# A change to a kernel

A Trainium2 kernel in Tile for eight cores. Each change is traced through the code before it is run; then its result is given, and at the end why.

## The inputs

From the reference program:

~~~python
kernel_name = 'mk_adaln_d1_jaxref_r8_ef8d47'
~~~

The reference program's inputs, by name, type and shape, before any split over the cores:

~~~text
L0_attn_x: bfloat16 [16, 256, 128]
L0_attn_inW_f: bfloat16 [512, 128]
L0_attn_convW_f: bfloat16 [256, 1, 4]
L0_attn_convB_f: bfloat16 [256]
L0_attn_xpW_f: bfloat16 [40, 256]
L0_attn_dtW_f: bfloat16 [256, 8]
L0_attn_dtB_f: bfloat16 [256]
L0_attn_Alog_f: bfloat16 [256, 16]
L0_attn_Dp_f: bfloat16 [256]
L0_attn_outW_f: bfloat16 [128, 256]
L0_attn_inW_b: bfloat16 [512, 128]
L0_attn_convW_b: bfloat16 [256, 1, 4]
L0_attn_convB_b: bfloat16 [256]
L0_attn_xpW_b: bfloat16 [40, 256]
L0_attn_dtW_b: bfloat16 [256, 8]
L0_attn_dtB_b: bfloat16 [256]
L0_attn_Alog_b: bfloat16 [256, 16]
L0_attn_Dp_b: bfloat16 [256]
L0_attn_outW_b: bfloat16 [128, 256]
L0_ffn_router_w: bfloat16 [8, 128]
L0_ffn_w1: bfloat16 [8, 128, 256]
L0_ffn_w2: bfloat16 [8, 256, 128]
L0_c: bfloat16 [16, 128]
L0_wmod: bfloat16 [128, 768]
~~~

## The kernel

This version passes the check below.

~~~python
from concourse import mybir
import concourse.bass as bass
AF = mybir.ActivationFunctionType
ALU = mybir.AluOpType
BF = mybir.dt.bfloat16
F32 = mybir.dt.float32
U32 = mybir.dt.uint32
def input_shard_spec():
    ax = ("core_a", "core_b", "hbm")
    return {"L0_attn_x": (ax, None, None), "L0_c": (ax, None)}
def kernel(tc, ins, outs):
    nc = tc.nc
    I = {k[3:]: v for k, v in ins.items()}
    out = outs[0]
    S = ("f", "b")
    W = lambda name, s: I[f"attn_{name}_{s}"]
    with tc.sbuf_pool(name="const", bufs=1) as cp, \
            tc.sbuf_pool(name="work", bufs=1) as wp, \
            tc.tile_pool(name="scratch", bufs=1, space=bass.MemoryType.DRAM) as dp, \
            tc.tile_pool(name="psum", bufs=2, space=bass.MemoryType.PSUM) as pp:
        def big(name):
            return pp.tile([128, 1024], F32, name=name, tag="big")
        def acc(name):
            return pp.tile([128, 512], F32, name=name, tag="acc")
        def misc(name):
            return pp.tile([128, 512], F32, name=name, tag="misc")
        def k1(shape, dt, name):
            return wp.tile(shape, dt, name=name, tag="k1", bufs=14)
        with tc.manual_schedule():
            body(nc, tc, I, S, W, out, cp, wp, dp, big, acc, misc, k1)
def body(nc, tc, I, S, W, out, cp, wp, dp, big, acc, misc, k1):
    crow = cp.tile([2, 128], BF, name="crow")
    rowsA = cp.tile([4, 128], BF, name="rowsA")
    rowsB = cp.tile([8, 128], BF, name="rowsB")
    x_sb = cp.tile([128, 4, 128], BF, name="x_sb")
    cw = cp.tile([128, 4, 4], BF, name="cw")
    wmod = cp.tile([128, 768], BF, name="wmod")
    al = cp.tile([128, 4, 16], BF, name="al")
    w1 = cp.tile([128, 8, 256], BF, name="w1")
    w2 = cp.tile([128, 16, 128], BF, name="w2")
    rw = cp.tile([8, 128], BF, name="rw")
    inw, xpn, dtn, own = {}, {}, {}, {}
    for s in S:
        inw[s] = k1([128, 4, 128], BF, f"inw_{s}")
        xpn[s] = cp.tile([40, 256], BF, name=f"xpn_{s}")
        dtn[s] = cp.tile([128, 2, 8], BF, name=f"dtn_{s}")
        own[s] = cp.tile([128, 256], BF, name=f"own_{s}")
    def ld_cw(eng, i):
        eng.dma_start(out=cw[:, 2 * i:2 * i + 2, :],
                      in_=W("convW", S[i])[:, :, :].rearrange("(c p) o k -> p c (o k)", p=128))
    def ld_row(eng, t, r, ap):
        eng.dma_start(out=t[r:r + 2, :], in_=ap.rearrange("(c p) -> c p", c=2))
    def ld_inw(s):
        nc.sync.dma_start(out=inw[s][:], in_=W("inW", s)[:, :].rearrange("(c p) d -> p c d", p=128))
    def ld_small(i):
        s = S[i]
        nc.sync.dma_start(out=xpn[s][:], in_=W("xpW", s)[:, :])
        nc.sync.dma_start(out=dtn[s][:], in_=W("dtW", s)[:, :].rearrange("(c p) r -> p c r", p=128))
        nc.sync.dma_start(out=al[:, 2 * i:2 * i + 2, :], in_=W("Alog", s)[:, :].rearrange("(c p) n -> p c n", p=128))
    nc.sync.dma_start(out=x_sb[:].rearrange("p (b j) d -> p b (j d)", b=2),
                      in_=I["attn_x"][:, :, :].rearrange("b (p j) d -> p b (j d)", j=2))
    nc.sync.dma_start(out=crow[:], in_=I["c"][:, :])
    ld_cw(nc.sync, 0)
    ld_inw("f")
    nc.sync.dma_start(out=wmod[:], in_=I["wmod"][:, :])
    ld_small(0)
    ld_inw("b")
    ld_cw(nc.sync, 1)
    ld_small(1)
    for r, (nm, s) in enumerate((("convB", "b"), ("dtB", "b"), ("Dp", "f"), ("Dp", "b"))):
        ld_row(nc.sync, rowsB, 2 * r, W(nm, s)[:])
    for s in S:
        nc.sync.dma_start(out=own[s][:], in_=W("outW", s)[:, :])
    nc.sync.dma_start(out=rw[:], in_=I["ffn_router_w"][:, :])
    ones = cp.tile([128, 128], F32, name="ones")
    nc.vector.memset(ones[:], 1.0)
    ident = cp.tile([128, 128], BF, name="ident")
    identf = cp.tile([128, 128], F32, name="identf")
    for t in (ident, identf):
        nc.gpsimd.affine_select(t[:], ones[:], pattern=[[1, 128]], compare_op=ALU.is_equal,
                                fill=0.0, base=0, channel_multiplier=-1)
    ld_row(nc.gpsimd, rowsA, 0, W("convB", "f")[:])
    ld_row(nc.gpsimd, rowsA, 2, W("dtB", "f")[:])
    warm = cp.tile([128, 512], BF, name="warm")
    nc.vector.memset(warm[:], 0.0)
    hpad = cp.tile([128, 2, 262], BF, name="hpad")
    nc.vector.memset(hpad[:, :, 0:3], 0.0)
    nc.vector.memset(hpad[:, :, 259:262], 0.0)
    nhalf = cp.tile([128, 4], F32, name="nhalf")
    nc.vector.memset(nhalf[:], -0.5)
    xpT, dtT = {}, {}
    for s in S:
        xpT[s] = cp.tile([128, 2, 48], BF, name=f"xpT_{s}")
        dtT[s] = cp.tile([8, 256], BF, name=f"dtT_{s}")
        nc.vector.memset(xpT[s][:, :, 24:32], 0.0)
    pw = big("ps_warm")
    psm = pw[:, 512:536]
    def warmup(n, w=512):
        for _ in range(n):
            nc.tensor.matmul(pw[:, 0:w], lhsT=warm[:, 0:128], rhs=warm[:, 0:w], start=True, stop=True)
    warmup(5)
    diagc = {0: None, 1: None}
    for i in range(2):
        diagc[i] = wp.tile([128, 2, 4, 128], BF, name=f"diagc{i}", tag="k2", bufs=2)
    def mk_diagc(i, cs):
        for c in cs:
            nc.gpsimd.affine_select(diagc[i][:, c, :, :], cw[:, 2 * i + c, :].unsqueeze(2).to_broadcast([128, 4, 128]),
                                    pattern=[[0, 4], [1, 128]], compare_op=ALU.is_equal,
                                    fill=0.0, base=0, channel_multiplier=-1)
    csil = cp.tile([128, 2], F32, name="csil")
    ps = misc("ps_c")
    nc.tensor.matmul(ps[:, 0:2], lhsT=crow[:], rhs=ident[0:2, 0:2], start=True, stop=True)
    nc.scalar.activation(csil[:], ps[:, 0:2], AF.Silu)
    cwf = cp.tile([128, 4], F32, name="cwf")
    mk_diagc(0, (0,))
    st = wp.tile([128, 4, 6], F32, name="st")
    mv = wp.tile([128, 4, 2], F32, name="mv")
    ve = wp.tile([128, 4], F32, name="ve")
    rstd = wp.tile([128, 4], F32, name="rstd")
    cs3 = cp.tile([128, 3, 2], BF, name="cs3")
    cr = wp.tile([128, 2, 2], F32, name="cr")
    xh = wp.tile([128, 4, 128], BF, name="xh")
    def stat(j):
        nc.vector.bn_stats(st[:, j, :], x_sb[:, j, :])
    def aggr(j):
        nc.vector.bn_aggr(mv[:, j, :], st[:, j, :])
    def rstd_b(b):
        sl = slice(2 * b, 2 * b + 2)
        nc.vector.tensor_scalar_add(ve[:, sl], mv[:, sl, 1], 1e-5)
        nc.gpsimd.tensor_tensor(rstd[:, sl], ve[:, sl], nhalf[:, 0:2], ALU.pow)
    def ln_x(q):
        nc.vector.tensor_scalar(xh[:, q, :], x_sb[:, q, :], mv[:, q, 0:1], rstd[:, q:q + 1], ALU.subtract, ALU.mult)
    stat(0)
    stat(1)
    aggr(0)
    nc.vector.tensor_copy(cwf[:], cw[:, 1, :])
    for k in range(4):
        nc.scalar.activation(diagc[0][:, 1, k, :], ident[:], AF.Copy, scale=cwf[:, k:k + 1])
    aggr(1)
    nc.vector.tensor_copy(cs3[:, 0, :], csil[:])
    rstd_b(0)
    nc.vector.tensor_sub(cr[:, 0, :], csil[:], cs3[:, 0, :])
    stat(2)
    nc.vector.tensor_copy(cs3[:, 1, :], cr[:, 0, :])
    stat(3)
    nc.vector.tensor_sub(cr[:, 1, :], cr[:, 0, :], cs3[:, 1, :])
    aggr(2)
    nc.vector.tensor_copy(cs3[:, 2, :], cr[:, 1, :])
    ln_x(0)
    ln_x(1)
    aggr(3)
    rstd_b(1)
    mk_diagc(1, (0, 1))
    mod = cp.tile([128, 12], F32, name="mod")
    sc1 = cp.tile([128, 4], F32, name="sc1")
    sa = lambda b: mod[:, b:b + 1]
    sb = lambda b: mod[:, 6 + b:7 + b]
    def mod_mm(js):
        for j in js:
            for k in range(3):
                nc.tensor.matmul(psm[:, 2 * j:2 * j + 2], lhsT=wmod[:, 128 * j:128 * j + 128], rhs=cs3[:, k, :],
                                 start=(k == 0), stop=(k == 2))
    cxw, zw = {}, {}
    for s in S:
        cxw[s] = cp.tile([128, 2, 4, 128], BF, name=f"cxw_{s}")
        zw[s] = cp.tile([128, 256], BF, name=f"zw_{s}")
    def prep_conv(i, c, eng):
        s = S[i]
        ps = acc("ps_cx")
        nc.tensor.matmul(ps[:], lhsT=inw[s][:, c, :], rhs=diagc[i][:, c, :, :].rearrange("p k e -> p (k e)"),
                         start=True, stop=True)
        eng(cxw[s][:, c, :, :].rearrange("p k e -> p (k e)"), ps[:])
    def prep_z(s, eng, pool):
        ps = pool("ps_zw")
        for c in range(2):
            nc.tensor.matmul(ps[:, 128 * c:128 * c + 128], lhsT=inw[s][:, 2 + c, :], rhs=ident[:],
                             start=True, stop=True)
        eng(zw[s][:], ps[:, 0:256])
    def prep_small(i, eng, pool):
        s = S[i]
        ps = pool("ps_xp")
        for c in range(2):
            nc.tensor.matmul(ps[:, 40 * c:40 * c + 40], lhsT=xpn[s][:, 128 * c:128 * c + 128],
                             rhs=ident[0:40, 0:40], start=True, stop=True)
        for c in range(2):
            nc.tensor.matmul(ps[0:8, 128 + 128 * c:256 + 128 * c], lhsT=dtn[s][:, c, :], rhs=ident[:],
                             start=True, stop=True)
        pv = ps[:, 0:80].rearrange("p (c e) -> p c e", c=2)
        eng(xpT[s][:, :, 0:24], pv[:, :, 0:24])
        eng(xpT[s][:, :, 32:48], pv[:, :, 24:40])
        eng(dtT[s][:], ps[0:8, 128:384])
    def ln_T(b, ps):
        for j in range(2):
            nc.tensor.matmul(ps[:, 128 * j:128 * j + 128], lhsT=xh[:, 2 * b + j, :], rhs=ident[:], start=True, stop=True)
    def ln_h(b, ps):
        nc.vector.tensor_scalar(hpad[:, b, 3:259].rearrange("p (t j) -> p j t", j=2),
                                ps[:, 0:256].rearrange("p (j t) -> p j t", j=2),
                                sc1[:, b:b + 1], sa(b), ALU.mult, ALU.add)
    vecA = cp.tile([128, 4], F32, name="vecA")
    vecB = cp.tile([128, 8], F32, name="vecB")
    convB = lambda i, c: vecA[:, c:c + 1] if i == 0 else vecB[:, c:c + 1]
    dtB = lambda i, c: vecA[:, 2 + c:3 + c] if i == 0 else vecB[:, 2 + c:3 + c]
    Dp = lambda i, c: vecB[:, 4 + 2 * i + c:5 + 2 * i + c]
    warmup(2)
    prep_conv(0, 0, nc.scalar.copy)
    warmup(1)
    mod_mm((0, 1))
    ps0 = misc("ps_xT")
    ln_T(0, ps0)
    nc.vector.tensor_scalar_add(sc1[:, 0:2], psm[:, 2:4], 1.0)
    nc.vector.tensor_copy(mod[:, 0:2], psm[:, 0:2])
    ln_h(0, ps0)
    prep_conv(0, 1, nc.scalar.copy)
    psr = misc("ps_rowsA")
    nc.tensor.matmul(psr[:, 0:4], lhsT=rowsA[:], rhs=ident[0:4, 0:4], start=True, stop=True)
    nc.scalar.copy(vecA[:], psr[:, 0:4])
    warmup(1, 256)
    ln_x(2)
    ln_x(3)
    u, sz, delta, duT, dtt, dB, cbc, ct, Bt = {}, {}, {}, {}, {}, {}, {}, {}, {}
    for s in S:
        for c in range(2):
            u[s, c] = cp.tile([128, 512], BF, name=f"u_{s}{c}")
            delta[s, c] = cp.tile([128, 512], F32, name=f"delta_{s}{c}")
            sz[s, c] = cp.tile([128, 512], BF, name=f"sz_{s}{c}")
        dtt[s] = cp.tile([8, 512], BF, name=f"dtt_{s}")
        ct[s] = cp.tile([48, 512], BF, name=f"ct_{s}")
        Bt[s] = cp.tile([128, 4, 16], BF, name=f"Bt_{s}")
    def bsl(bs):
        return slice(256 * bs[0], 256 * bs[-1] + 256)
    def u_mm(i, c, bs, ps):
        s = S[i]
        for n, b in enumerate(bs):
            for k in range(4):
                o = k if s == "f" else 6 - k
                nc.tensor.matmul(ps[:, 256 * n:256 * n + 256], lhsT=cxw[s][:, c, k, :], rhs=hpad[:, b, o:o + 256],
                                 start=(k == 0), stop=(k == 3))
    def u_silu(i, c, bs, ps):
        nc.scalar.activation(u[S[i], c][:, bsl(bs)], ps[:, 0:256 * len(bs)], AF.Silu, bias=convB(i, c))
    def z_mm(s, c, ps):
        nc.tensor.matmul(ps[:], lhsT=zw[s][:, 128 * c:128 * c + 128], rhs=hpad[:, :, 3:259], start=True, stop=True)
    def z_silu(s, c, ps):
        nc.scalar.activation(sz[s, c][:], ps[:], AF.Silu)
    def dc_mm(s, bs, ps):
        for c in range(2):
            nc.tensor.matmul(ps[0:48, 0:256 * len(bs)], lhsT=xpT[s][:, c, :], rhs=u[s, c][:, bsl(bs)],
                             start=(c == 0), stop=(c == 1))
    def dtt_cp(s, bs, ps, eng):
        eng(dtt[s][:, bsl(bs)], ps[0:8, 0:256 * len(bs)])
    def ct_cp(s, bs, ps):
        nc.vector.tensor_copy(ct[s][32:48, bsl(bs)], ps[32:48, 0:256 * len(bs)])
    def c_bcast(s, b, split):
        cd = dp.tile([16, 256], BF, name=f"cd_{s}{b}")
        nc.sync.dma_start(out=cd[:], in_=ct[s][32:48, 256 * b:256 * b + 256])
        cbc[s, b] = cp.tile([128, 16, 256], BF, name=f"cbc_{s}{b}", tag="cbc", bufs=3)
        n = 16 // split
        for g in range(split):
            nc.sync.dma_start(out=cbc[s, b][:, n * g:n * g + n, :],
                              in_=cd[n * g:n * g + n, :].unsqueeze(0).to_broadcast([128, n, 256]))
    def B_mm(s, bs, ps):
        for b in bs:
            for k in range(2):
                q = 2 * b + k
                for c in range(2):
                    nc.tensor.matmul(ps[:, 16 * q:16 * q + 16], lhsT=u[s, c][:, 128 * q:128 * q + 128],
                                     rhs=xpT[s][:, c, 8:24], start=(c == 0), stop=(c == 1))
    def B_cp(s, bs, ps):
        q = slice(2 * bs[0], 2 * bs[-1] + 2)
        nc.vector.tensor_copy(Bt[s][:, q, :].rearrange("p a n -> p (a n)"), ps[:, 16 * q.start:16 * q.stop])
    def B_diag(s, b, split):
        for k in range(2):
            dB[s, 2 * b + k] = cp.tile([128, 16, 128], BF, name=f"dB_{s}{2 * b + k}", tag="dB", bufs=6)
        n = 16 // split
        for g in range(split):
            for k in range(2):
                nc.gpsimd.affine_select(dB[s, 2 * b + k][:, n * g:n * g + n, :],
                                        Bt[s][:, 2 * b + k, n * g:n * g + n].unsqueeze(2).to_broadcast([128, n, 128]),
                                        pattern=[[0, n], [1, 128]], compare_op=ALU.is_equal,
                                        fill=0.0, base=0, channel_multiplier=-1)
    def dt_mm(s, c, bs, ps):
        nc.tensor.matmul(ps[:, 0:256 * len(bs)], lhsT=dtT[s][:, 128 * c:128 * c + 128], rhs=dtt[s][:, bsl(bs)],
                         start=True, stop=True)
    def sp_act(i, c, bs, ps):
        nc.scalar.activation(delta[S[i], c][:, bsl(bs)], ps[:, 0:256 * len(bs)], AF.Softplus, bias=dtB(i, c))
    def du_mul(s, b):
        r = []
        for c in range(2):
            d = wp.tile([128, 256], BF, name=f"du{c}", tag=f"du{c}", bufs=2)
            nc.vector.tensor_mul(d[:], delta[s, c][:, 256 * b:256 * b + 256], u[s, c][:, 256 * b:256 * b + 256])
            r.append(d)
        return r
    def du_T(s, b, du, eng, ps):
        duT[s, b] = cp.tile([128, 2, 256], BF, name=f"duT_{s}{b}")
        for c in range(2):
            for k in range(2):
                nc.tensor.matmul(ps[:, 256 * k + 128 * c:256 * k + 128 * c + 128],
                                 lhsT=du[c][:, 128 * k:128 * k + 128], rhs=ident[:], start=True, stop=True)
        eng(duT[s, b][:].rearrange("p a d -> p (a d)"), ps[:])
    A = cp.tile([128, 4, 16], F32, name="A")
    def mk_A(i):
        ea = wp.tile([128, 32], F32, name=f"ea{i}")
        nc.scalar.activation(ea[:], al[:, 2 * i:2 * i + 2, :].rearrange("p a n -> p (a n)"), AF.Exp)
        nc.scalar.activation(A[:, 2 * i:2 * i + 2, :].rearrange("p a n -> p (a n)"), ea[:], AF.Copy, scale=-1.0)
    vcopy = nc.vector.tensor_copy
    psu = big("ps_u")
    for c in range(2):
        u_mm(0, c, (0,), psu[:, 512 * c:512 * c + 512])
        u_silu(0, c, (0,), psu[:, 512 * c:512 * c + 512])
        if c == 0:
            ps1 = misc("ps_xT")
            ln_T(1, ps1)
            ln_h(1, ps1)
    prep_small(0, vcopy, misc)
    prep_z("f", vcopy, misc)
    for c in range(2):
        ps = acc("ps_u")
        u_mm(0, c, (1,), ps)
        u_silu(0, c, (1,), ps)
    psr = misc("ps_rowsB")
    nc.tensor.matmul(psr[:, 0:8], lhsT=rowsB[:], rhs=ident[0:8, 0:8], start=True, stop=True)
    vcopy(vecB[:], psr[:, 0:8])
    psd0 = misc("ps_dc")
    dc_mm("f", (0,), psd0)
    dtt_cp("f", (0,), psd0, vcopy)
    for c in range(2):
        ps = acc("ps_z")
        z_mm("f", c, ps)
        z_silu("f", c, ps)
    psb = misc("ps_B")
    B_mm("f", (0,), psb)
    B_cp("f", (0,), psb)
    B_diag("f", 0, 4)
    ct_cp("f", (0,), psd0)
    c_bcast("f", 0, 4)
    psc = big("ps_cxb")
    for c in range(2):
        nc.tensor.matmul(psc[:, 512 * c:512 * c + 512], lhsT=inw["b"][:, c, :],
                         rhs=diagc[1][:, c, :, :].rearrange("p k e -> p (k e)"), start=True, stop=True)
    psd1 = misc("ps_dc")
    dc_mm("f", (1,), psd1)
    dtt_cp("f", (1,), psd1, vcopy)
    spd = [acc("ps_dt"), acc("ps_dt")]
    for b in range(2):
        for c in range(2):
            nc.tensor.matmul(spd[c][:, 256 * b:256 * b + 256], lhsT=dtT["f"][:, 128 * c:128 * c + 128],
                             rhs=dtt["f"][:, 256 * b:256 * b + 256], start=True, stop=True)
            nc.scalar.activation(delta["f", c][:, 256 * b:256 * b + 256], spd[c][:, 256 * b:256 * b + 256],
                                 AF.Softplus, bias=dtB(0, c))
    mod_mm((2, 3, 4, 5))
    vcopy(mod[:, 2:12], psm[:, 2:12])
    for c in range(2):
        vcopy(cxw["b"][:, c, :, :].rearrange("p k e -> p (k e)"), psc[:, 512 * c:512 * c + 512])
    psb = misc("ps_B")
    B_mm("f", (1,), psb)
    B_cp("f", (1,), psb)
    ct_cp("f", (1,), psd1)
    c_bcast("f", 1, 1)
    nc.sync.dma_start(out=w1[:], in_=I["ffn_w1"][:, :, :].rearrange("e d f -> d e f"))
    nc.sync.dma_start(out=w2[:], in_=I["ffn_w2"][:, :, :].rearrange("e (c p) d -> p (e c) d", p=128))
    mk_A(0)
    warmup(3)
    du = du_mul("f", 0)
    du_T("f", 0, du, vcopy, misc("ps_duT"))
    du = du_mul("f", 1)
    groups = [(i, c, g) for i in range(2) for c in range(2) for g in range(4)]
    SEQ = [(0, 0), (1, 0), (0, 1), (2, 0), (1, 1), (3, 0), (2, 1), (4, 0), (3, 1), (5, 0), (6, 0), (4, 1), (7, 0)]
    SEQ += [(q, 0) for q in range(8, 16)] + [(q, 1) for q in (5, 6, 7)] + [(q, 1) for q in range(8, 16)]
    ON_DVE = {1, 10, 16, 20, 31}
    NOW = {20, 31}
    dA, pbs, hs, hcs, yps, yg = {}, {}, {}, {}, {}, {}
    dgD = cp.tile([128, 4, 128], BF, name="dgD")
    halves = []
    def exps(q, bs, ks=range(4)):
        i, c, g = groups[q]
        s = S[i]
        if (q, bs[0]) not in dA:
            if len(bs) == 2:
                t = wp.tile([128, 2, 4, 256], F32, name="dA", tag="dA", bufs=6)
            else:
                if not halves:
                    p = wp.tile([128, 2, 4, 256], F32, name="dA", tag="dA", bufs=6)
                    halves.extend([p[:, 0:1, :, :], p[:, 1:2, :, :]])
                t = halves.pop(0)
            rc = 0 if s == "f" else 255
            nc.vector.memset(t[:, :, :, rc:rc + 1], 0.0)
            for n, b in enumerate(bs):
                dA[q, b] = t[:, n, :, :]
            dA["t", q, bs[0]] = t
        t = dA["t", q, bs[0]]
        lo = 1 if s == "f" else 0
        src = delta[s, c][:].rearrange("p (b t) -> p b t", b=2)
        for k in ks:
            nc.scalar.activation(t[:, :, k, lo:lo + 255], src[:, bs[0]:bs[-1] + 1, lo:lo + 255], AF.Exp,
                                 scale=A[:, 2 * i + c, 4 * g + k:4 * g + k + 1])
    def dbu(k):
        q, b = SEQ[k]
        i, c, g = groups[q]
        s = S[i]
        pb = big("ps_dbu")
        pbs[k] = pb
        pv = pb[:].rearrange("p (n t) -> p n t", n=4)
        for h in range(2):
            for k_ in range(2):
                nc.tensor.matmul(pv[:, 2 * h:2 * h + 2, 128 * k_:128 * k_ + 128],
                                 lhsT=duT[s, b][:, k_, 128 * c:128 * c + 128],
                                 rhs=dB[s, 2 * b + k_][:, 4 * g + 2 * h:4 * g + 2 * h + 2, :], start=True, stop=True)
    def scan(k):
        q, b = SEQ[k]
        s = S[groups[q][0]]
        pb = pbs[k]
        h_ = wp.tile([128, 1024], BF, name="h_", tag="h_", bufs=3)
        hs[k] = h_
        a_ = dA[q, b].rearrange("p n t -> p (n t)")
        nsp = 4 if k in (0, 13) else 1
        for m in range(nsp):
            sl = slice(1024 // nsp * m, 1024 // nsp * (m + 1))
            if s == "f":
                nc.vector.tensor_tensor_scan(h_[:, sl], a_[:, sl], pb[:, sl], 0.0, ALU.mult, ALU.add)
            else:
                nc.vector.tensor_tensor_scan(h_[:, sl][:, ::-1], a_[:, sl][:, ::-1], pb[:, sl][:, ::-1], 0.0,
                                             ALU.mult, ALU.add)
    def hc(k):
        q, b = SEQ[k]
        i, c, g = groups[q]
        hcs[k] = wp.tile([128, 1024], BF, name="hc", tag="hc", bufs=4)
        eng = nc.vector if k in ON_DVE else nc.gpsimd
        eng.tensor_mul(hcs[k][:], hs[k][:], cbc[S[i], b][:, 4 * g:4 * g + 4, :].rearrange("p n t -> p (n t)"))
    def ysum(k):
        q, b = SEQ[k]
        i, c, g = groups[q]
        if g == 0:
            yps[b] = acc("ps_y")
            nc.tensor.matmul(yps[b][:, 0:256], lhsT=dgD[:, 2 * i + c, :], rhs=u[S[i], c][:, 256 * b:256 * b + 256],
                             start=True, stop=False)
        nc.tensor.matmul(yps[b][:, 0:256], lhsT=ident[:], rhs=warm[:, 0:256], start=False, stop=False)
        for m in range(4):
            nc.tensor.matmul(yps[b][:, 0:256], lhsT=ident[:], rhs=hcs[k][:, 256 * m:256 * m + 256],
                             start=False, stop=(g == 3 and m == 3))
    def ygate(k):
        q, b = SEQ[k]
        i, c, g = groups[q]
        if g == 3:
            yg[b, i, c] = wp.tile([128, 256], BF, name=f"yg{b}{i}{c}")
            nc.vector.tensor_mul(yg[b, i, c][:], yps[b][:, 0:256], sz[S[i], c][:, 256 * b:256 * b + 256])
    exps(0, (0,))
    exps(1, (0,))
    dbu(0)
    B_diag("f", 1, 1)
    nc.gpsimd.affine_select(dgD[:], vecB[:, 4:8].unsqueeze(2).to_broadcast([128, 4, 128]),
                            pattern=[[0, 4], [1, 128]], compare_op=ALU.is_equal,
                            fill=0.0, base=0, channel_multiplier=-1)
    exps(0, (1,))
    exps(2, (0, 1))
    gates = cp.tile([128, 4], F32, name="gates")
    hga = cp.tile([128, 2], F32, name="hga")
    dga = cp.tile([128, 2, 128], BF, name="dga")
    owT = cp.tile([128, 2, 2, 2, 128], BF, name="owT")
    gbb = cp.tile([128, 2, 128], F32, name="gbb")
    rT = cp.tile([128, 8], F32, name="rT")
    iota8 = cp.tile([128, 8], F32, name="iota8")
    def bg_gates():
        P = nc.gpsimd
        P.tensor_scalar(sc1[:, 2:4], mod[:, 8:10], 1.0, None, ALU.add)
        gt = wp.tile([128, 3, 4], F32, name="gt")
        for i, col in enumerate((4, 10)):
            g = mod[:, col:col + 2]
            sl = slice(2 * i, 2 * i + 2)
            P.tensor_scalar(gt[:, 0, sl], g, 0.0, 2.0, ALU.is_ge, ALU.mult)
            P.tensor_scalar(gt[:, 0, sl], gt[:, 0, sl], -1.0, None, ALU.add)
            P.tensor_tensor(gt[:, 1, sl], g, gt[:, 0, sl], ALU.mult)
            P.tensor_scalar(gt[:, 1, sl], gt[:, 1, sl], 0.25, None, ALU.max)
            P.tensor_tensor(gates[:, sl], gt[:, 1, sl], gt[:, 0, sl], ALU.mult)
        P.tensor_scalar(hga[:], gates[:, 0:2], 0.5, None, ALU.mult)
        P.affine_select(dga[:], hga[:].unsqueeze(2).to_broadcast([128, 2, 128]),
                        pattern=[[0, 2], [1, 128]], compare_op=ALU.is_equal,
                        fill=0.0, base=0, channel_multiplier=-1)
        P.iota(iota8[:], pattern=[[1, 8]], base=0, channel_multiplier=0, allow_small_or_imprecise_dtypes=True)
    def bg_ow(i):
        ps = misc("ps_ow")
        for c in range(2):
            nc.tensor.matmul(ps[:, 256 * c:256 * c + 256], lhsT=own[S[i]][:, 128 * c:128 * c + 128],
                             rhs=dga[:].rearrange("p b o -> p (b o)"), start=True, stop=True)
        nc.scalar.copy(owT[:, :, i, :, :].rearrange("p b c o -> p c b o"),
                       ps[:].rearrange("p (c b o) -> p c b o", c=2, b=2))
    def bg_gb():
        dg = wp.tile([128, 2, 128], F32, name="dg")
        for b in range(2):
            nc.scalar.activation(dg[:, b, :], identf[:], AF.Copy, scale=gates[:, 2 + b:3 + b])
        ps = misc("ps_gb")
        nc.tensor.matmul(ps[:, 0:256], lhsT=ones[:], rhs=dg[:].rearrange("p b o -> p (b o)"), start=True, stop=True)
        nc.tensor.matmul(ps[:, 256:264], lhsT=rw[:], rhs=ident[0:8, 0:8], start=True, stop=True)
        nc.scalar.copy(gbb[:].rearrange("p b o -> p (b o)"), ps[:, 0:256])
        nc.scalar.copy(rT[:], ps[:, 256:264])
    T = {0: {}, 1: {}}
    units = [(i, c) for i in range(2) for c in range(2)]
    def t_o(b, units, ps):
        for j in range(2):
            for i, c in units:
                nc.tensor.matmul(ps[j][:, 0:128], lhsT=yg[b, i, c][:].rearrange("p (t j) -> p j t", j=2)[:, j, :],
                                 rhs=owT[:, b, i, c, :], start=((i, c) == (0, 0)), stop=((i, c) == (1, 1)))
    def t_x1(b, ps):
        t = T[b]
        x1 = t["x1"] = k1([128, 2, 128], F32, f"x1_{b}")
        st2 = wp.tile([128, 2, 6], F32, name=f"st2_{b}")
        mv2 = wp.tile([128, 2, 2], F32, name=f"mv2_{b}")
        ve2 = wp.tile([128, 2], F32, name=f"ve2_{b}")
        rs2 = wp.tile([128, 2], F32, name=f"rs2_{b}")
        for j in range(2):
            nc.vector.tensor_add(x1[:, j, :], ps[j][:, 0:128], x_sb[:, 2 * b + j, :])
        for j in range(2):
            nc.vector.bn_stats(st2[:, j, :], x1[:, j, :])
        for j in range(2):
            nc.vector.bn_aggr(mv2[:, j, :], st2[:, j, :])
        nc.vector.tensor_scalar_add(ve2[:], mv2[:, :, 1], 1e-5)
        nc.gpsimd.tensor_tensor(rs2[:], ve2[:], nhalf[:, 0:2], ALU.pow)
        t["mv2"], t["rs2"] = mv2, rs2
        if b == 0:
            t_xh2(b)
    def t_xh2(b):
        t = T[b]
        xh2 = t["xh2"] = k1([128, 2, 128], F32, f"xh2_{b}")
        for j in range(2):
            (nc.gpsimd if b == 0 else nc.vector).tensor_scalar(
                xh2[:, j, :], t["x1"][:, j, :], t["mv2"][:, j, 0:1], t["rs2"][:, j:j + 1], ALU.subtract, ALU.mult)
    def t_h2(b):
        t = T[b]
        ps = [misc("ps_hT"), misc("ps_hT")]
        for j in range(2):
            nc.tensor.transpose(ps[j][:, 0:128], t["xh2"][:, j, :], identf[:])
        h2f = t["h2f"] = k1([128, 256], F32, f"h2f_{b}")
        h2 = t["h2"] = wp.tile([128, 256], BF, name=f"h2_{b}")
        def h2a(o, j):
            nc.scalar.activation(o[:, 128 * j:128 * j + 128], ps[j][:, 0:128], AF.Identity,
                                 scale=sc1[:, 2 + b:3 + b], bias=sb(b))
        def h2v(o, j):
            nc.vector.tensor_scalar(o[:, 128 * j:128 * j + 128], ps[j][:, 0:128], sc1[:, 2 + b:3 + b], sb(b),
                                    ALU.mult, ALU.add)
        if b == 0:
            for o in (h2, h2f):
                for j in range(2):
                    h2a(o, j)
        else:
            h2v(h2, 0)
            h2a(h2, 1)
            h2a(h2f, 0)
            h2v(h2f, 1)
        t["gl"] = {}
        t["oe"] = wp.tile([128, 4, 2, 2, 128], BF, name=f"oe_{b}", tag="oe", bufs=1)
    def t_router(b):
        t = T[b]
        ps = misc("ps_r")
        for j in range(2):
            nc.tensor.matmul(ps[:, 8 * j:8 * j + 8], lhsT=t["h2f"][:, 128 * j:128 * j + 128], rhs=rT[:],
                             start=True, stop=True)
        lg = t["lg"] = wp.tile([128, 2, 8], F32, name=f"lg_{b}")
        (nc.scalar.copy if b == 0 else vcopy)(lg[:].rearrange("p j e -> p (j e)"), ps[:, 0:16])
    def t_e1(b, e):
        t = T[b]
        ps = (misc, acc)[e % 2 if b == 1 else 0]("ps_e1")
        for c in range(2):
            nc.tensor.matmul(ps[:, 256 * c:256 * c + 256], lhsT=w1[:, e, 128 * c:128 * c + 128], rhs=t["h2"][:],
                             start=True, stop=True)
        gl = t["gl"][e] = k1([128, 2, 256], BF, "gl")
        nc.scalar.activation(gl[:].rearrange("p c t -> p (c t)"), ps[:], AF.Gelu)
    def t_top(b):
        t = T[b]
        lg = t["lg"]
        mx = wp.tile([128, 2, 8], F32, name=f"mx_{b}")
        ix = wp.tile([128, 2, 8], U32, name=f"ix_{b}")
        ixf = t["ixf"] = wp.tile([128, 2, 2], F32, name=f"ixf_{b}")
        dd = wp.tile([128, 2], F32, name=f"dd_{b}")
        th = t["th"] = wp.tile([128, 2], F32, name=f"th_{b}")
        for j in range(2):
            nc.vector.max(mx[:, j, :], lg[:, j, :])
        nc.vector.tensor_sub(dd[:], mx[:, :, 0], mx[:, :, 1])
        nc.scalar.activation(th[:], dd[:], AF.Tanh, scale=0.5)
        for j in range(2):
            nc.vector.max_index(ix[:, j, :], mx[:, j, :], lg[:, j, :])
        nc.vector.tensor_copy(ixf[:], ix[:, :, 0:2])
    def t_we(b):
        t = T[b]
        ww = wp.tile([128, 2, 2], F32, name=f"ww_{b}")
        nc.vector.tensor_scalar(ww[:, 0, :], t["th"][:], 0.5, 0.5, ALU.mult, ALU.add)
        nc.vector.tensor_scalar(ww[:, 1, :], t["th"][:], -0.5, 0.5, ALU.mult, ALU.add)
        wf = wp.tile([128, 2, 2, 8], F32, name=f"wf_{b}")
        for j in range(2):
            for k in range(2):
                nc.vector.tensor_scalar(wf[:, k, j, :], iota8[:], t["ixf"][:, j, k:k + 1], ww[:, k, j:j + 1],
                                        ALU.is_equal, ALU.mult)
        we = t["we"] = wp.tile([128, 2, 8], F32, name=f"we_{b}")
        nc.vector.tensor_add(we[:], wf[:, 0, :, :], wf[:, 1, :, :])
    def t_e2(b, p):
        t = T[b]
        ps = misc("ps_e2") if b == 0 else big("ps_e2")
        for j in range(2):
            for e in (2 * p, 2 * p + 1):
                o = 256 * j + 128 * (e % 2)
                for c in range(2):
                    nc.tensor.matmul(ps[:, o:o + 128], lhsT=t["gl"][e][:, c, 128 * j:128 * j + 128],
                                     rhs=w2[:, 2 * e + c, :], start=(c == 0), stop=(c == 1))
        if b == 0:
            for j in range(2):
                for e in range(2):
                    nc.scalar.activation(t["oe"][:, p, j, e, :], ps[:, 256 * j + 128 * e:256 * j + 128 * e + 128],
                                         AF.Copy, scale=t["we"][:, j, 2 * p + e:2 * p + e + 1])
        else:
            nc.vector.tensor_mul(t["oe"][:, p, :, :, :],
                                 ps[:, 0:512].rearrange("p (j e d) -> p j e d", j=2, e=2),
                                 t["we"][:, :, 2 * p:2 * p + 2].unsqueeze(3).to_broadcast([128, 2, 2, 128]))
    def t_sum(b, p):
        t = T[b]
        if p == 0:
            t["ps_f"] = (misc if b == 0 else acc)("ps_f")
        for e in range(2):
            nc.tensor.matmul(t["ps_f"][:, 0:256], lhsT=ident[:], rhs=t["oe"][:, p, :, e, :],
                             start=(p == 0 and e == 0), stop=(p == 3 and e == 1))
    def tail_warm():
        pz = big("ps_warm")
        for _ in range(6):
            nc.tensor.matmul(pz[:, 0:512], lhsT=warm[:, 0:128], rhs=warm[:], start=True, stop=True)
    def t_out(b):
        t = T[b]
        ft = k1([128, 2, 128], F32, f"ft_{b}")
        nc.vector.tensor_mul(ft[:], t["ps_f"][:, 0:256].rearrange("p (j d) -> p j d", j=2),
                             gbb[:, b, :].unsqueeze(1).to_broadcast([128, 2, 128]))
        mine = wp.tile([128, 256], BF, name=f"mine_{b}")
        nc.vector.tensor_add(mine[:], ft[:].rearrange("p j d -> p (j d)"), t["x1"][:].rearrange("p j d -> p (j d)"))
        every = wp.tile([128, 8, 256], BF, name=f"every{b}")
        with tc.collective(replica_groups=[list(range(8))], shared_outs=[every[:]], sems=1) as cc:
            (recv,) = cc.sems
            cc.remote_dma_broadcast_einops(every[:], mine[:], remote_sem=recv, repeat="R p f -> S p R f")
            cc.wait_inc(recv, 16, acquire=[every[:]])
        nc.sync.dma_start(out=out[:, :, :].rearrange("(r b) (p j) d -> b p r (j d)", b=2, j=2)[b], in_=every[:])
    keep = {}
    tailE = [(q, (0,)) for q in range(9, 16)] + [(q, (1,)) for q in (5, 6, 7)] + [(q, (1,)) for q in range(8, 16)]
    def nextE():
        exps(*tailE.pop(0))
    def slot_pe(k):
        if k == 0:
            exps(1, (1,))
            du_T("f", 1, du, vcopy, misc("ps_duT"))
            bg_gates()
        elif k == 1:
            exps(3, (0, 1))
        elif k == 2:
            exps(4, (0, 1))
            prep_z("b", nc.scalar.copy, misc)
            prep_small(1, nc.scalar.copy, misc)
        elif k == 3:
            mk_A(1)
        elif k == 4:
            exps(5, (0,))
            keep["u0"] = misc("ps_u")
            u_mm(1, 0, (0, 1), keep["u0"])
        elif k == 5:
            keep["u1"] = misc("ps_u")
            u_mm(1, 1, (0, 1), keep["u1"])
        elif k == 6:
            for c in range(2):
                u_silu(1, c, (0, 1), keep[f"u{c}"])
            for c in range(2):
                ps = misc("ps_z")
                z_mm("b", c, ps)
                z_silu("b", c, ps)
            exps(6, (0,))
        elif k == 8:
            keep["dc"] = misc("ps_dc")
            dc_mm("b", (0, 1), keep["dc"])
            dtt_cp("b", (0, 1), keep["dc"], nc.scalar.copy)
            keep["B"] = misc("ps_B")
            B_mm("b", (0, 1), keep["B"])
        elif k == 9:
            B_cp("b", (0, 1), keep["B"])
            ct_cp("b", (0, 1), keep["dc"])
            c_bcast("b", 0, 1)
            exps(7, (0,))
            B_diag("b", 0, 1)
        elif k == 10:
            for c in range(2):
                ps = misc("ps_dt")
                dt_mm("b", c, (0, 1), ps)
                sp_act(1, c, (0, 1), ps)
        elif k == 11:
            keep["du"] = du_mul("b", 0)
            exps(8, (0,), range(0, 2))
        elif k == 12:
            nextE(), nextE(), nextE(), nextE()
        elif k == 14:
            keep["du"] = du_mul("b", 1)
        elif k == 15:
            du_T("b", 1, keep["du"], nc.scalar.copy, misc("ps_duT"))
            B_diag("b", 1, 1)
            c_bcast("b", 1, 1)
        elif k == 16:
            bg_ow(0)
        elif k == 17:
            bg_ow(1)
        elif k == 18:
            bg_gb()
        elif k == 22:
            pso = [misc("ps_o"), misc("ps_o")]
            t_o(0, units, pso)
            t_x1(0, pso)
        elif k == 24:
            t_h2(0)
        elif k == 25:
            t_router(0)
        elif k == 26:
            t_top(0)
            t_e1(0, 0)
            t_e1(0, 1)
        elif k == 27:
            t_we(0)
            t_e1(0, 2)
            t_e1(0, 3)
        elif k == 28:
            t_e1(0, 4)
            t_e1(0, 5)
        elif k == 29:
            t_e1(0, 6)
            t_e1(0, 7)
        elif k == 30:
            t_e2(0, 0)
            t_e2(0, 1)
        elif k == 31:
            t_e2(0, 2)
            t_e2(0, 3)
        if 13 <= k and tailE and k != 26:
            nextE()
        if 17 <= k <= 20:
            nextE()
    last = len(SEQ) - 1
    for k in range(len(SEQ)):
        if k < last and k != 12:
            dbu(k + 1)
        if k >= 2 and k - 2 not in NOW:
            ysum(k - 2)
        if k - 1 in NOW:
            ysum(k - 1)
        if k == 12:
            du_T("b", 0, keep["du"], nc.scalar.copy, misc("ps_duT"))
            exps(8, (0,), range(2, 4))
            dbu(13)
        scan(k)
        if k in NOW or k not in ON_DVE:
            hc(k)
        if k >= 1 and k - 1 in ON_DVE and k - 1 not in NOW:
            hc(k - 1)
        for m in (k - 2, k - 1):
            if m >= 0 and ((m in NOW) == (m == k - 1)):
                ygate(m)
        slot_pe(k)
    pso = [misc("ps_o"), misc("ps_o")]
    t_o(1, units[:3], pso)
    ysum(last - 1)
    ysum(last)
    ygate(last)
    t_o(1, units[3:], pso)
    t_x1(1, pso)
    for p in range(4):
        t_sum(0, p)
    t_out(0)
    tail_warm()
    t_xh2(1)
    t_h2(1)
    t_e1(1, 0)
    t_router(1)
    t_e1(1, 1)
    t_top(1)
    for e in range(2, 8):
        t_e1(1, e)
    t_we(1)
    t_e2(1, 0)
    t_e2(1, 1)
    t_sum(1, 0)
    t_e2(1, 2)
    t_sum(1, 1)
    t_e2(1, 3)
    t_sum(1, 2)
    t_sum(1, 3)
    t_out(1)
~~~

## The check

Each version is built for the chip and then run in the instruction-level simulator with its race detector on. The run must end, and the outputs must be finite and agree with the reference within bounds. A version can fail by a data race, a semaphore race, a deadlock, NaN or inf, wrong values, a read of memory that it has not written, or a refusal by the build. The simulator fills memory that was never written with NaN and refuses most reads of bytes that still belong to an earlier tile. Tile gives a tile its slot at its first write; tiles of one tag take their slots in the order in which the code first writes them, while other ready work may be reordered; a deadlock over slots is found when the kernel is built.

## Change 1, to the kernel above

~~~diff
--- before.py
+++ after.py
@@ -302,10 +302,10 @@
         nc.scalar.activation(ea[:], al[:, 2 * i:2 * i + 2, :].rearrange("p a n -> p (a n)"), AF.Exp)
         nc.scalar.activation(A[:, 2 * i:2 * i + 2, :].rearrange("p a n -> p (a n)"), ea[:], AF.Copy, scale=-1.0)
     vcopy = nc.vector.tensor_copy
-    psu = big("ps_u")
     for c in range(2):
-        u_mm(0, c, (0,), psu[:, 512 * c:512 * c + 512])
-        u_silu(0, c, (0,), psu[:, 512 * c:512 * c + 512])
+        ps = acc("ps_u")
+        u_mm(0, c, (0,), ps)
+        u_silu(0, c, (0,), ps)
         if c == 0:
             ps1 = misc("ps_xT")
             ln_T(1, ps1)
@@ -316,56 +316,53 @@
         ps = acc("ps_u")
         u_mm(0, c, (1,), ps)
         u_silu(0, c, (1,), ps)
-    psr = misc("ps_rowsB")
-    nc.tensor.matmul(psr[:, 0:8], lhsT=rowsB[:], rhs=ident[0:8, 0:8], start=True, stop=True)
-    vcopy(vecB[:], psr[:, 0:8])
     psd0 = misc("ps_dc")
     dc_mm("f", (0,), psd0)
     dtt_cp("f", (0,), psd0, vcopy)
+    psb = misc("ps_B")
+    B_mm("f", (0,), psb)
+    B_cp("f", (0,), psb)
+    B_diag("f", 0, 4)
     for c in range(2):
         ps = acc("ps_z")
         z_mm("f", c, ps)
         z_silu("f", c, ps)
-    psb = misc("ps_B")
-    B_mm("f", (0,), psb)
-    B_cp("f", (0,), psb)
-    B_diag("f", 0, 4)
     ct_cp("f", (0,), psd0)
     c_bcast("f", 0, 4)
+    psd1 = misc("ps_dc")
+    dc_mm("f", (1,), psd1)
+    dtt_cp("f", (1,), psd1, vcopy)
+    psb = misc("ps_B")
+    B_mm("f", (1,), psb)
     psc = big("ps_cxb")
     for c in range(2):
         nc.tensor.matmul(psc[:, 512 * c:512 * c + 512], lhsT=inw["b"][:, c, :],
                          rhs=diagc[1][:, c, :, :].rearrange("p k e -> p (k e)"), start=True, stop=True)
-    psd1 = misc("ps_dc")
-    dc_mm("f", (1,), psd1)
-    dtt_cp("f", (1,), psd1, vcopy)
-    spd = [acc("ps_dt"), acc("ps_dt")]
-    for b in range(2):
-        for c in range(2):
-            nc.tensor.matmul(spd[c][:, 256 * b:256 * b + 256], lhsT=dtT["f"][:, 128 * c:128 * c + 128],
-                             rhs=dtt["f"][:, 256 * b:256 * b + 256], start=True, stop=True)
-            nc.scalar.activation(delta["f", c][:, 256 * b:256 * b + 256], spd[c][:, 256 * b:256 * b + 256],
-                                 AF.Softplus, bias=dtB(0, c))
+    for c in range(2):
+        vcopy(cxw["b"][:, c, :, :].rearrange("p k e -> p (k e)"), psc[:, 512 * c:512 * c + 512])
+    B_cp("f", (1,), psb)
+    ct_cp("f", (1,), psd1)
+    for c in range(2):
+        ps = acc("ps_dt")
+        dt_mm("f", c, (0, 1), ps)
+        sp_act(0, c, (0, 1), ps)
+    psr = misc("ps_rowsB")
+    nc.tensor.matmul(psr[:, 0:8], lhsT=rowsB[:], rhs=ident[0:8, 0:8], start=True, stop=True)
+    vcopy(vecB[:], psr[:, 0:8])
     mod_mm((2, 3, 4, 5))
     vcopy(mod[:, 2:12], psm[:, 2:12])
-    for c in range(2):
-        vcopy(cxw["b"][:, c, :, :].rearrange("p k e -> p (k e)"), psc[:, 512 * c:512 * c + 512])
-    psb = misc("ps_B")
-    B_mm("f", (1,), psb)
-    B_cp("f", (1,), psb)
-    ct_cp("f", (1,), psd1)
     c_bcast("f", 1, 1)
     nc.sync.dma_start(out=w1[:], in_=I["ffn_w1"][:, :, :].rearrange("e d f -> d e f"))
     nc.sync.dma_start(out=w2[:], in_=I["ffn_w2"][:, :, :].rearrange("e (c p) d -> p (e c) d", p=128))
     mk_A(0)
-    warmup(3)
+    warmup(4)
     du = du_mul("f", 0)
     du_T("f", 0, du, vcopy, misc("ps_duT"))
     du = du_mul("f", 1)
     groups = [(i, c, g) for i in range(2) for c in range(2) for g in range(4)]
     SEQ = [(0, 0), (1, 0), (0, 1), (2, 0), (1, 1), (3, 0), (2, 1), (4, 0), (3, 1), (5, 0), (6, 0), (4, 1), (7, 0)]
     SEQ += [(q, 0) for q in range(8, 16)] + [(q, 1) for q in (5, 6, 7)] + [(q, 1) for q in range(8, 16)]
-    ON_DVE = {1, 10, 16, 20, 31}
+    ON_DVE = {1, 10, 20, 31}
     NOW = {20, 31}
     dA, pbs, hs, hcs, yps, yg = {}, {}, {}, {}, {}, {}
     dgD = cp.tile([128, 4, 128], BF, name="dgD")
@@ -424,7 +421,9 @@
         i, c, g = groups[q]
         hcs[k] = wp.tile([128, 1024], BF, name="hc", tag="hc", bufs=4)
         eng = nc.vector if k in ON_DVE else nc.gpsimd
-        eng.tensor_mul(hcs[k][:], hs[k][:], cbc[S[i], b][:, 4 * g:4 * g + 4, :].rearrange("p n t -> p (n t)"))
+        cv = cbc[S[i], b][:, 4 * g:4 * g + 4, :].rearrange("p n t -> p (n t)")
+        for sl in ((slice(0, 512), slice(512, 1024)) if k == 31 else (slice(0, 1024),)):
+            eng.tensor_mul(hcs[k][:, sl], hs[k][:, sl], cv[:, sl])
     def ysum(k):
         q, b = SEQ[k]
         i, c, g = groups[q]
@@ -453,6 +452,7 @@
     exps(2, (0, 1))
     gates = cp.tile([128, 4], F32, name="gates")
     hga = cp.tile([128, 2], F32, name="hga")
+    hgb = cp.tile([128, 2], F32, name="hgb")
     dga = cp.tile([128, 2, 128], BF, name="dga")
     owT = cp.tile([128, 2, 2, 2, 128], BF, name="owT")
     gbb = cp.tile([128, 2, 128], F32, name="gbb")
@@ -471,6 +471,7 @@
             P.tensor_scalar(gt[:, 1, sl], gt[:, 1, sl], 0.25, None, ALU.max)
             P.tensor_tensor(gates[:, sl], gt[:, 1, sl], gt[:, 0, sl], ALU.mult)
         P.tensor_scalar(hga[:], gates[:, 0:2], 0.5, None, ALU.mult)
+        P.tensor_scalar(hgb[:], gates[:, 2:4], 0.5, None, ALU.mult)
         P.affine_select(dga[:], hga[:].unsqueeze(2).to_broadcast([128, 2, 128]),
                         pattern=[[0, 2], [1, 128]], compare_op=ALU.is_equal,
                         fill=0.0, base=0, channel_multiplier=-1)
@@ -485,7 +486,7 @@
     def bg_gb():
         dg = wp.tile([128, 2, 128], F32, name="dg")
         for b in range(2):
-            nc.scalar.activation(dg[:, b, :], identf[:], AF.Copy, scale=gates[:, 2 + b:3 + b])
+            nc.scalar.activation(dg[:, b, :], identf[:], AF.Copy, scale=hgb[:, b:b + 1])
         ps = misc("ps_gb")
         nc.tensor.matmul(ps[:, 0:256], lhsT=ones[:], rhs=dg[:].rearrange("p b o -> p (b o)"), start=True, stop=True)
         nc.tensor.matmul(ps[:, 256:264], lhsT=rw[:], rhs=ident[0:8, 0:8], start=True, stop=True)
@@ -541,9 +542,9 @@
                     h2a(o, j)
         else:
             h2v(h2, 0)
-            h2a(h2, 1)
+            h2a(h2f, 1)
+            h2v(h2, 1)
             h2a(h2f, 0)
-            h2v(h2f, 1)
         t["gl"] = {}
         t["oe"] = wp.tile([128, 4, 2, 2, 128], BF, name=f"oe_{b}", tag="oe", bufs=1)
     def t_router(b):
@@ -577,18 +578,18 @@
         for j in range(2):
             nc.vector.max_index(ix[:, j, :], mx[:, j, :], lg[:, j, :])
         nc.vector.tensor_copy(ixf[:], ix[:, :, 0:2])
+        oh = wp.tile([128, 2, 2, 8], F32, name=f"oh_{b}")
+        nc.vector.tensor_tensor(oh[:], iota8[:].unsqueeze(1).unsqueeze(1).to_broadcast([128, 2, 2, 8]),
+                                ixf[:].unsqueeze(3).to_broadcast([128, 2, 2, 8]), ALU.is_equal)
+        sd = t["sd"] = wp.tile([128, 2, 2, 8], F32, name=f"sd_{b}")
+        nc.vector.tensor_add(sd[:, 0, :, :], oh[:, :, 0, :], oh[:, :, 1, :])
+        nc.vector.tensor_sub(sd[:, 1, :, :], oh[:, :, 0, :], oh[:, :, 1, :])
     def t_we(b):
         t = T[b]
-        ww = wp.tile([128, 2, 2], F32, name=f"ww_{b}")
-        nc.vector.tensor_scalar(ww[:, 0, :], t["th"][:], 0.5, 0.5, ALU.mult, ALU.add)
-        nc.vector.tensor_scalar(ww[:, 1, :], t["th"][:], -0.5, 0.5, ALU.mult, ALU.add)
-        wf = wp.tile([128, 2, 2, 8], F32, name=f"wf_{b}")
-        for j in range(2):
-            for k in range(2):
-                nc.vector.tensor_scalar(wf[:, k, j, :], iota8[:], t["ixf"][:, j, k:k + 1], ww[:, k, j:j + 1],
-                                        ALU.is_equal, ALU.mult)
         we = t["we"] = wp.tile([128, 2, 8], F32, name=f"we_{b}")
-        nc.vector.tensor_add(we[:], wf[:, 0, :, :], wf[:, 1, :, :])
+        for j in range(2):
+            nc.vector.scalar_tensor_tensor(we[:, j, :], t["sd"][:, 1, j, :], t["th"][:, j:j + 1], t["sd"][:, 0, j, :],
+                                           ALU.mult, ALU.add)
     def t_e2(b, p):
         t = T[b]
         ps = misc("ps_e2") if b == 0 else big("ps_e2")
@@ -618,13 +619,15 @@
         pz = big("ps_warm")
         for _ in range(6):
             nc.tensor.matmul(pz[:, 0:512], lhsT=warm[:, 0:128], rhs=warm[:], start=True, stop=True)
-    def t_out(b):
+    def t_mine(b):
         t = T[b]
         ft = k1([128, 2, 128], F32, f"ft_{b}")
         nc.vector.tensor_mul(ft[:], t["ps_f"][:, 0:256].rearrange("p (j d) -> p j d", j=2),
                              gbb[:, b, :].unsqueeze(1).to_broadcast([128, 2, 128]))
-        mine = wp.tile([128, 256], BF, name=f"mine_{b}")
+        mine = t["mine"] = wp.tile([128, 256], BF, name=f"mine_{b}")
         nc.vector.tensor_add(mine[:], ft[:].rearrange("p j d -> p (j d)"), t["x1"][:].rearrange("p j d -> p (j d)"))
+    def t_out(b):
+        mine = T[b]["mine"]
         every = wp.tile([128, 8, 256], BF, name=f"every{b}")
         with tc.collective(replica_groups=[list(range(8))], shared_outs=[every[:]], sems=1) as cc:
             (recv,) = cc.sems
@@ -689,8 +692,9 @@
             keep["du"] = du_mul("b", 1)
         elif k == 15:
             du_T("b", 1, keep["du"], nc.scalar.copy, misc("ps_duT"))
+            c_bcast("b", 1, 1)
+        elif k == 20:
             B_diag("b", 1, 1)
-            c_bcast("b", 1, 1)
         elif k == 16:
             bg_ow(0)
         elif k == 17:
@@ -750,7 +754,8 @@
             if m >= 0 and ((m in NOW) == (m == k - 1)):
                 ygate(m)
         slot_pe(k)
-    pso = [misc("ps_o"), misc("ps_o")]
+    pso = big("ps_o")
+    pso = [pso[:, 0:512], pso[:, 512:1024]]
     t_o(1, units[:3], pso)
     ysum(last - 1)
     ysum(last)
@@ -759,18 +764,22 @@
     t_x1(1, pso)
     for p in range(4):
         t_sum(0, p)
-    t_out(0)
     tail_warm()
     t_xh2(1)
     t_h2(1)
+    t_mine(0)
     t_e1(1, 0)
     t_router(1)
     t_e1(1, 1)
     t_top(1)
-    for e in range(2, 8):
-        t_e1(1, e)
+    t_e1(1, 2)
+    t_e1(1, 3)
     t_we(1)
+    t_e1(1, 4)
+    t_e1(1, 5)
     t_e2(1, 0)
+    t_e1(1, 6)
+    t_e1(1, 7)
     t_e2(1, 1)
     t_sum(1, 0)
     t_e2(1, 2)
@@ -778,4 +787,6 @@
     t_e2(1, 3)
     t_sum(1, 2)
     t_sum(1, 3)
+    t_out(0)
+    t_mine(1)
     t_out(1)
~~~

### Trace

1. Hunks, in order.
- First `u_mm` pair: two `big` halves become two `acc` tiles.
- "f" prologue: `ps_rowsB` moves later. `B_mm`/`B_cp`/`B_diag` for ("f",0) precede z. The `psc` copies, `psd1` and the second `psb` are reordered. The four Softplus pieces become two 512-wide ones. `warmup(4)` replaces `warmup(3)`.
- `ON_DVE` loses 16. `hc` is split in two for k=31.
- New `hgb` [128,2] feeds `bg_gb`.
- `t_h2(1)`: ACT now writes both halves of `h2f`, DVE both halves of `h2`.
- `t_top`/`t_we`: new `oh`, `sd`, and `scalar_tensor_tensor`.
- `t_out` is split into `t_mine` and `t_out`.
- `B_diag("b",1,1)` moves from slot 15 to slot 20.
- Tail: `ps_o` goes from two `misc` tiles to one `big` tile. `t_mine(0)` moves behind `t_h2(1)`, expert work is interleaved, and `t_out(0)` comes late.

2. PSUM budget. `big` is 1024 fp32 = 4 KiB = 2 banks, times 2 bufs = 4 banks; `acc` takes 2 and `misc` 2. That is 8 of 8, unchanged. So each of `acc` and `misc` has exactly two live tiles at any time.

3. `acc` in the prologue: ps_cx, ps_cx, u(b0) x2, u(b1) x2, z x2, dt x2, then ps_y. Each has one reader that is printed before the tile two places later is written. The matmul width in `dt_mm("f", c, (0,1), ps)` is 512 fp32, which is one bank. No cycle here.

4. `big` in the prologue: `pw` stays live until `warmup(4)`. `psc` takes the second slot, read by the two `vcopy` calls into `cxw["b"]`. `dbu(0)` comes after. In the starting code `psc` was the third `big` tile while `pw` was still live, so a slot is taken from whichever is free and not by strict rotation. Nothing blocks.

5. `misc` in the prologue: `psd0` and the first `psb` are live together. `B_cp` frees `psb`, and `ct_cp("f",(0,),psd0)` frees `psd0` before `psd1` is written. The pair `psd1` and second `psb` is freed by `B_cp` and `ct_cp` before `ps_rowsB`. Two slots suffice.

6. Is `vecB` read before its later write? Its readers are `dgD`, after `B_diag("f", 1, 1)`, and `convB(1,c)`/`dtB(1,c)` at slots 6 and 10. `vcopy(vecB[:], psr[:, 0:8])` is printed ahead of all of them.

7. Is `B_diag("b",1,1)` at slot 20 too late? SEQ indices 0–12 are the mixed list, 13–20 are (8..15,0), 21–23 are (5..7,1), and 24–31 are (8..15,1). The first reader of `dB["b",2]` is `dbu(24)`, traced in trip 23. The `dB` order is f0 f1 f2 f3 b0 b1 b2 b3 over 6 slots. b2 and b3 reuse f0 and f1, last read by `dbu(12)`. It is in time.

8. Arithmetic. Old weights were 0.5 ± 0.5·th. New `we` = (oh0−oh1)·th + (oh0+oh1), twice the old, and `hgb` halves the gate. The product agrees for b=0 and b=1, since both use `gbb` and the new `t_we`. Operands: `sd[:, 1, j, :]` is [128,8] with a [128,1] scalar, all SBUF and starting at partition 0. `oh[:, :, 0, :]` is [128,2,8] and matches `sd[:, 0, :, :]`. `hgb` is written in `bg_gates` (slot 0) and read in slot 18. Values hold.

9. The tail, `misc` slots. `t_sum(0,0)` does `t["ps_f"] = (misc if b == 0 else acc)("ps_f")`, so `ps_f` for b=0 holds one of the two `misc` slots. Its only reader is the `tensor_mul(ft[:], t["ps_f"]...)` that now sits in `t_mine(0)`. Formerly `t_out(0)` ran that multiplication before `tail_warm()`, `t_xh2(1)` and `t_h2(1)`. Now it is after them.
`t_h2(1)` starts with `ps = [misc("ps_hT"), misc("ps_hT")]`, both written by `nc.tensor.transpose`. First transpose (j=0): the earlier `ps_e2` tiles are drained by the ACT copies of slot 31, so it takes the second slot. Second transpose (j=1): occupied are `ps_f` and `ps_hT` 0, so it must wait for one of them.

10. Can `ps_hT` 0 be released first? Its readers are `h2v(h2, 0)` on DVE and `h2a(h2f, 0)` on ACT. In the new order ACT runs `h2a(h2f, 1)` before `h2a(h2f, 0)`, and `h2a(h2f, 1)` reads `ps[1]`, the tile that has no slot. On ACT's in-order queue it cannot be passed. Should the scheduler reorder the two, `h2a(h2f, 0)` could go ahead, but `manual_schedule` suggests printed order; that point needs step 11.

11. Can `ps_f` be released first? In printed order DVE meets `h2v(h2, 1)`, which reads `ps[1]`, before `t_mine(0)`. The Trainium skill's page on PSUM says VectorE and ScalarE queues are strict FIFO, so DVE stands at `h2v(h2, 1)`. Could a scheduler lift the multiplication ahead? Its output `ft_0` is a `k1` tile, and `k1` tiles are first written in code order: xh2_1, h2f_1, ft_0. The first write of `h2f_1` is `h2a(h2f, 1)`, which reads `ps[1]`. So the lift is barred too: `ft_0` waits for `h2f_1`, which waits for `ps[1]`, which waits for `ps_f`'s slot, which waits for `ft_0`. The only escape would be the swap inside ACT noted in step 10, against the printed order under `manual_schedule`.

12. Did the move of `ps_o` to `big` give a third `misc` slot? No: `bufs=2` is the pool's count. It only frees `misc` from `ps_o` earlier, and `ps_f` still keeps one slot.

13. Remaining places. `ps_o` in `big`: the two halves are separate banks, and `dbu(31)` and `dbu(30)` are drained by their scans. `mine_0` and `every0` are distinct tiles, and the collectives stay in order 0 then 1. `k1` has 14 slots, with `xh2_0` and `h2f_0` long finished, so its capacity is not the trouble.

14. Weighing: values, operands and the prologue hold. The tail asks for three live `misc` tiles (`ps_f`, `ps_hT`, `ps_hT`) from two slots, and the release of `ps_f` stands behind work needing the third. With the printed order this holds on every run, and it should be found while the slots are assigned. Forecast: a deadlock over `misc` slots at `t_h2(1)`.

Verdict before the run: it deadlocks (chance of passing: 4 in 100).

### Result

The version deadlocked.

~~~text
concourse.bass_interp.DeadlockException: Deadlock detected!
Tile ps_hT_1404 (needed by I-1406, InstMatmult from kernel.py::530) is waiting for a slot of tag 'misc' of pool 'psum' (bufs=2); all of that tag's slots are held by ps_f_1384, ps_hT_1403.
If the tiles on a line above must be live at the same time, raise bufs= for their tag or give some of them another tag.
Core 0, ins I-1410, InstActivation from kernel.py::534 deadlocked waiting for instruction I-1406, InstMatmult from kernel.py::530 to complete in instruction I-1410
Core 0, ins I-1411, InstTensorScalarPtr from kernel.py::537 deadlocked waiting for instruction I-1410, InstActivation from kernel.py::534 to complete in instruction I-1411
Core 0, ins I-1412, InstActivation from kernel.py::534 deadlocked waiting for instruction I-1410, InstActivation from kernel.py::534 to start in instruction I-1412
Core 0, ins I-1415, InstTensorTensor from kernel.py::625 deadlocked waiting for instruction I-1411, InstTensorScalarPtr from kernel.py::537 to start in instruction I-1415
Core 0, ins I-1415, InstTensorTensor from kernel.py::625 deadlocked waiting for instruction I-1410, InstActivation from kernel.py::534 to start in instruction I-1415
Core 0, ins I-1417, InstTensorTensor from kernel.py::628 deadlocked waiting for instruction I-1415, InstTensorTensor from kernel.py::625 to complete in instruction I-1417
Core 0, ins I-1419, InstMatmult from kernel.py::562 deadlocked waiting for instruction I-1411, InstTensorScalarPtr from kernel.py::537 to complete in instruction I-1419
Core 0, ins I-1419, InstMatmult from kernel.py::562 deadlocked waiting for instruction I-1406, InstMatmult from kernel.py::530 to start in instruction I-1419
Core 0, ins I-1420, InstMatmult from kernel.py::562 deadlocked waiting for instruction I-1411, InstTensorScalarPtr from kernel.py::537 to complete in instruction I-1420
Core 0, ins I-1420, InstMatmult from kernel.py
~~~

## Trying a fix

Steps 9 to 11 of the trace found this fault: ps_f_1384 and ps_hT_1403 hold both misc slots, ps_hT_1404 waits at I-1406, and I-1415, the ft multiplication of line 625 that would release ps_f_1384, waits for I-1410 and I-1411.

~~~diff
--- before.py
+++ after.py
@@ -612,5 +612,5 @@
         t = T[b]
         if p == 0:
-            t["ps_f"] = (misc if b == 0 else acc)("ps_f")
+            t["ps_f"] = acc("ps_f")
         for e in range(2):
             nc.tensor.matmul(t["ps_f"][:, 0:256], lhsT=ident[:], rhs=t["oe"][:, p, :, e, :],
~~~

With ps_f of b=0 in acc, both ps_hT tiles fit misc and t_mine(0) keeps its place. In acc, ygate(last) has read the last ps_y before t_sum(0,0). ps_f then shares two slots with ps_e1 of e=1, and t_mine(0) releases it before e=3 needs a slot. PSUM stays at 8 banks. The risk is a race or wrong value behind the deadlock; the recounted big, k1 and dB orders show none. Chance of passing: 90 in 100.

The patched version passed the check.

The pass confirms that `acc` has room for `ps_f` beside the `ps_y` and `ps_e1` tiles, and that the check finds nothing else behind the deadlock; the patched version was not run on a chip. The patch cures the fault and keeps every line of the change. It gives up one `acc` slot until `t_mine(0)` has read `ps_f`. Moving `t_mine(0)` ahead of `t_h2(1)` is another place, untested.

## Why change 1 failed

The rule that decides the case is that a tile's slot returns only after its last access, so three live tiles cannot share a tag of two slots when that access waits behind work on the third. The messages show it: both holders stay while their readers wait. Before the change `t_out(0)` read `ps_f` ahead of `t_h2(1)`, which protected these lines.

On a chip. The build stops while the instructions are being ordered, so no program exists and nothing reaches a chip.

The trace in hindsight. The forecast of the deadlock was right; step 9 decided it by counting three live `misc` tiles against two slots, step 11 closed the way out through `ps_f`, and step 10 left the way out through the first `ps_hT` to the printed order.

Step 2's "exactly two live tiles at any time" is wrong as worded: two slots allow at most two. Step 3 holds for the prologue, but its spacing does not extend to every later `ps_y`: the one begun at (4, 1) is read by `ygate(23)`, after the one two places later, begun at (12, 0), is written. That does no harm, because a slot is taken from whichever is free.

Step 10 left open whether ACT could swap its two `h2f` activations; the message settles it, since I-1412 waits for I-1410 to start. Both grounds of step 11 fit the message: I-1415 waits for I-1411 to start, which is the order on DVE, and for I-1410 to start. I-1415 and I-1410 share no tile, so the second wait fits the first-write order of the `k1` tiles `h2f_1` and `ft_0`.

The patched version passed with the rest of the change in place, so the prologue, the new weights and the later collectives, which steps 3 to 8 and 13 judged sound, stood the check as well.

To carry over. When a tile's last reader is moved later past code that allocates from the same tag, count the live tiles of that tag against `bufs`, and check whether the reader now stands behind an instruction that needs the missing slot.
